# A change to a kernel

A Trainium2 kernel in raw Bass. Each change is traced through the code before it is run; then its result is given, and at the end why.

## The inputs

From the reference program:

~~~python
kernel_name = 'mk_cond_seq_d2_seqx_r2_52c14e'
~~~

The reference program's inputs, by name, type and shape:

~~~text
x: float32 [8, 512, 512]
cond_1024: float32 [8, 512]
L0_cond_g1: float32 [512]
L0_cond_w_ada1: float32 [1024, 512]
L0_cond_b_ada1: float32 [1024]
L0_cond_w_qkv: float32 [1536, 512]
L0_cond_b_qkv: float32 [1536]
L0_cond_w_proj: float32 [512, 512]
L0_cond_b_proj: float32 [512]
L0_cond_g2: float32 [512]
L0_cond_w_ada2: float32 [1024, 512]
L0_cond_b_ada2: float32 [1024]
L0_cond_w_fc1: float32 [2048, 512]
L0_cond_b_fc1: float32 [2048]
L0_cond_w_fc2: float32 [512, 2048]
L0_cond_b_fc2: float32 [512]
L1_cond_norm1_w: float32 [512]
L1_cond_film1_w: float32 [512, 1024]
L1_cond_film1_b: float32 [1024]
L1_cond_q_w: float32 [512, 512]
L1_cond_q_b: float32 [512]
L1_cond_k_w: float32 [512, 512]
L1_cond_k_b: float32 [512]
L1_cond_v_w: float32 [512, 512]
L1_cond_v_b: float32 [512]
L1_cond_proj_w: float32 [512, 512]
L1_cond_proj_b: float32 [512]
L1_cond_norm2_w: float32 [512]
L1_cond_film2_w: float32 [512, 1024]
L1_cond_film2_b: float32 [1024]
L1_cond_mlp_w1: float32 [512, 2048]
L1_cond_mlp_b1: float32 [2048]
L1_cond_mlp_w2: float32 [2048, 512]
L1_cond_mlp_b2: float32 [512]
~~~

## The kernel

This version passes the check below. Parts that the changes do not touch are left out, as marked.

~~~python
from contextlib import ExitStack
import concourse.bass as bass
from concourse import mybir
import numpy as np
ALU = mybir.AluOpType
ACT = mybir.ActivationFunctionType
AX = mybir.AxisListType
F32 = mybir.dt.float32
BF16 = mybir.dt.bfloat16
FP8 = mybir.dt.float8e4
P = 128
B, T, D, H = 8, 512, 512, 16
HD = D // H
FF = 4 * D
TT = T // P
KC = D // P
# ... lines 17 to 25 left out
N_BIAS = 36
# ... lines 27 to 31 left out
VALUE = 2 * HD + 2
# ... lines 33 to 37 left out
    def __init__(self, sem, per, start=0):
        self.sem, self.per, self.start = sem, per, start
# ... lines 40 to 47 left out
def slots():
    return [(c, n) for c in range(KC + 1) for n in range(HEADS + (LEAD if c == 0 else 0))]
# ... lines 50 to 58 left out
def later(at, n):
    return divmod(at[0] * HEADS + at[1] + n, HEADS)
def place(*entries):
    table = {}
    for at, job in entries:
        table.setdefault(at, []).append(job)
    return table
VALUES_AT = {later((c + 1, 4 * j), VALUE_LAG[c]): c * G + j for c in range(KC) for j in range(G)}
COPY_AT = {later(at, COPY_LAG): h for at, h in VALUES_AT.items()}
HEAD_AT = {later(at, READ_LAG): h for at, h in VALUES_AT.items()}
# ... lines 69 to 71 left out
NORM_AT = ((1, 14), (1, 15), (2, 0), (2, 1))
SQUARE_AT = ((1, 6), (1, 8), (1, 10), (1, 12))
PT_AT, PT_READ = (((0, 3), (0, 10), (0, 15)), ((0, 3), (0, 12), (0, 15)))
# ... lines 75 to 93 stand in the diff
        RAMP_PE.setdefault(at, []).extend([("total", w)] if m == 0 else [])
# ... lines 95 to 100 stand in the diff
LOW_AT = {(0, 17): 0, (1, 11): 1, (2, 11): 2, (3, 13): 3}
LOW_DVE = [e for e in range(KC * HEADS) if e >= FIRST_DVE]
LOW_POOL = [e for e in range(KC * HEADS) if e not in LOW_DVE]
def count_to(tiles, e):
    return sum(1 for n in tiles if n <= e)
def block0_jobs():
    jobs = []
    turn = [0]
    def general(name):
        jobs.append((name, turn[0] % 4))
# ... lines 111 to 119 left out
    turn[0] = 0
# ... lines 121 to 156 left out
def two_blocks(nc, a, out):
# ... lines 158 to 162 left out
    with ExitStack() as ctx:
# ... lines 164 to 169 left out
        memory = sb("memory", [P, MEMORY])
# ... lines 171 to 191 left out
        ident, ones = fp32(P), fp32(P)
# ... lines 193 to 196 left out
        bias_cols = fp32(N_BIAS)
# ... lines 198 to 212 left out
        stack_w = memory[:, stack_at:top[0]]
        x0, y = fp32(TT, D), fp32(TT, D)
        y_int, xq = bf16(TT, D), bf16(KC, T)
        values = bf16(TT, H, VALUE)
# ... lines 217 to 226 left out
        x1, y1 = fp32(TT, D), fp32(TT, D)
# ... lines 228 to 238 left out
        banks = ctx.enter_context(nc.psum_tensor("banks", [P, 8, 512], F32))
# ... lines 240 to 254 left out
        x_in = signal("x_in", 16 * TT)
        ada_in = signal("ada_in", 32)
        film_in = signal("film_in", 1)
        sq0 = signal("sq0", 8)
# ... lines 259 to 315 left out
        prep = {name: sem(f"prep_{name}") for name in (
            "const", "abs", "total", "ternary", "turned", "read", "chain", "cond", "cond_turned",
            "cond_copied", "emb", "emb_done", "rows_out", "film_turned", "film_copied", "bias_turned",
            "bias_copied", "split_high", "split_low", "ones_rows", "scales_ready", "join_full",
            "join_hi", "join_small", "joined")}
        join_free = [sem(f"join_free{n}") for n in range(2)]
        join_in = [sem(f"join_in{n}") for n in range(4)]
        loaded = {name: sem(f"loaded_{name}") for name in (
            "ada1", "ada2", "qkv", "proj", "fc1", "fc2", "film1", "film2", "cond", "rows", "cols")}
        row_in = [sem(f"row_in{e}") for e in range(4)]
# ... lines 326 to 329 left out
        block = ctx.enter_context(nc.Block())
        acts_w = memory[:, first_act:first_act + 8192]
        ring_w = ring_top_w
# ... lines 333 to 339 stand in the diff
        WEIGHTS = {"ada1": (big, ada_w[0], 2 * D, D, 4), "qkv": (acts_w[:, 0:6144], w0_qkv, 3 * D, D, 0),
                   "proj": (acts_w[:, 6144:8192], w0_proj, D, D, 1), "ada2": (ring_w[:, 0:4096], ada_w[1], 2 * D, D, 5),
                   "fc1": (acts_w, w0_fc1, FF, D, 2), "fc2": (ring_w, w0_fc2, D, FF, 3)}
        EARLY, LATE = ("ada1", "qkv"), ("proj", "ada2", "fc1", "fc2")
        CHUNKS = {w: rows * cols // (P * KC * D) for w, (_, _, rows, cols, _) in WEIGHTS.items()}
        def chunk(w, n):
            stage, dst, _, cols, _ = WEIGHTS[w]
# ... lines 347 to 349 left out
            for q in range(4):
                k, r = (q, 4 * n) if cols == D else (4 * n + q, 0)
                turns.append(([part[:, m, q * P:(q + 1) * P] for m in range(4)], dst[:, k, r * P:(r + 4) * P]))
            return part, turns
        parts_of = {w: 2 if CHUNKS[w] > 2 else 1 for w in WEIGHTS}
        abs_done, tern_done, col = {}, {}, 0
        abs_cols = {}
        for w in EARLY + LATE:
# ... lines 358 to 404 stand in the diff
            sp.wait_ge(prep["turned"], 4 * CHUNKS["ada1"])
            load_film(sp, 2)
# ... lines 407 to 419 stand in the diff
            eng.dma_start(stage.rearrange("p (r c) -> p r c", c=cols), src).then_inc(loaded[w], 16)
        def load_film(sp, e):
            sp.dma_start(film_w[e], a[f"L1_cond_film{e - 1}_w"].rearrange("(k p) n -> p k n", p=P)
                         ).then_inc(loaded[f"film{e - 1}"], 16)
        def store_ada(sp, e):
            sp.wait_ge(prep["emb_done"], EMB_ORDER.index(e) + 1)
            sp.dma_start(ada_d[:, e * 2 * D:(e + 1) * 2 * D], rows2[e].rearrange("p k n -> p (k n)")
                         ).then_inc(prep["rows_out"], 16)
# ... lines 428 to 430 left out
        def load_ada(sp, rows, i, n):
            row = rows[i, n * 2 * D:(n + 1) * 2 * D]
            sp.dma_start(ada.rearrange("p a n -> p (a n)"), row.partition_broadcast(P)).then_inc(ada_in.sem, 16)
# ... lines 434 to 451 left out
        def split_low(pool, n):
            pool.wait_ge(prep["split_high"], n + 1)
            pool.tensor_tensor(ring[:, n % UNITS, KC * D:2 * KC * D], pieces[n % 2],
                               ring[:, n % UNITS, 0:KC * D], ALU.subtract).then_inc(prep["split_low"], 1)
        def load_plain(act):
            names = ("L1_cond_q_w", "L1_cond_k_w", "L1_cond_v_w", "L1_cond_proj_w")
            for n, name in enumerate(names):
                act.dma_start(plain[n], a[name].rearrange("(k p) n -> p k n", p=P)).then_inc(join_in[n], 16)
        def join_take(pe, n):
# ... lines 461 to 471 stand in the diff
                mm.then_inc(prep["join_full"], 1)
        def join_product(pe, left, right, first, rows=range(KC)):
            for n in range(2):
                pe.wait_ge(join_free[n], first // 2)
            if first == JOIN_VP:
                pe.wait_ge(join_in[3], 16)
            for m in rows:
                b = join_take(pe, first + m)
                for k in range(KC):
# ... lines 481 to 494 stand in the diff
            mm.then_inc(prep["join_full"], 1)
        def join_value_bias(pe):
            b = join_take(pe, VALUE_BIAS)
# ... lines 498 to 509 stand in the diff
            for m in rows:
                act.wait_ge(prep["join_full"], first + m + 1)
                act.activation(joined[u][:, m * D:(m + 1) * D], banks[:, 6 + m % 2], ACT.Copy
                               ).then_inc(prep["join_hi"], 1)
        def join_low(dve, u, first, rows=range(KC)):
            for m in rows:
                dve.wait_ge(prep["join_hi"], KC * u + m + 1)
                dve.tensor_tensor(joined[u][:, (KC + m) * D:(KC + m + 1) * D], banks[:, 6 + m % 2],
                                  joined[u][:, m * D:(m + 1) * D], ALU.subtract).then_inc(join_free[m % 2], 1)
        def store_joined(act, u, first):
            for n in range(2):
                act.wait_ge(join_free[n], first // 2 + 2)
            act.dma_start(weights_d[u], joined[u]).then_inc(joined_out, 16)
        def join_rows(dve):
            dve.wait_ge(prep["bias_copied"], 1)
            dve.tensor_tensor(bq_times_bk, bias_cols[:, 8:12], bias_cols[:, 12:16], ALU.mult
                              ).then_inc(prep["join_small"], 1)
            for k in range(KC):
                dve.tensor_scalar(value_rows[:, k], ones, bias_cols[:, 16 + k:17 + k], None, ALU.mult
                                  ).then_inc(prep["join_small"], 1)
        def read_small(dve):
            b = 6 + SMALL % 2
            dve.wait_ge(prep["join_full"], SMALL + 1)
# ... lines 533 to 538 left out
            dve.wait_ge(prep["join_full"], VALUE_BIAS + 1)
            dve.tensor_tensor(bias_row[:, BP1], banks[:, 6 + VALUE_BIAS % 2], bias_row[:, BP1], ALU.add
                              ).then_inc(prep["joined"], 1)
        def magnitudes(act, w, part):
            stage, _, rows, cols, _ = WEIGHTS[w]
            first, end = abs_cols[w]
            n = rows * cols // P // (end - first)
            act.wait_ge(loaded[w], 16)
            if first + part > 0:
                act.wait_ge(prep["abs"], first + part)
            dump = (w0_fc2 if w in ("fc1", "fc2") else w0_fc1).rearrange("p k n -> p (k n)").bitcast(BF16)
            act.activation(dump[:, 0:n], stage[:, part * n:(part + 1) * n], ACT.Abs,
                           accum_out=abs_w[:, first + part:first + part + 1]).then_inc(prep["abs"], 1)
        def read_early(act, w):
            at = 4 * tern_done[w]
            for n in range(CHUNKS[w]):
                for _, dst in chunk(w, n)[1]:
                    act.wait_ge(prep["turned"], at + 1)
                    act.activation(dst, banks[:, at % 4], ACT.Identity, bias=-MAGIC, saturate=False
                                   ).then_inc(prep["read"], 1)
                    at += 1
        def read_late(act, w, n, pair):
            for q in pair:
                _, dst = chunk(w, n)[1][q]
                job = late_no["turn", w, n, q]
                act.wait_ge(prep["join_full"], job + 1)
                act.activation(dst, banks[:, 6 + job % 2], ACT.Identity, bias=-MAGIC, saturate=False
# ... lines 566 to 575 stand in the diff
            pool.memset(ones, 1.0).then_inc(prep["const"], 1)
            pool.memset(half_neg, -0.5).then_inc(prep["const"], 1)
            pool.memset(rms_eps, RMS_EPS).then_inc(prep["const"], 1)
            pool.wait_ge(prep["const"], 4)
            pool.affine_select(out=ident, in_=ident, compare_op=ALU.not_equal, fill=1.0, base=0,
                               pattern=[[-1, P]], channel_multiplier=1).then_inc(prep["const"], 1)
            pool.wait_ge(prep["const"], 5)
            pool.tensor_scalar(ident_bf, ident, 1.0, None, ALU.mult).then_inc(prep["const"], 1)
            pool.wait_ge(prep["const"], 6)
        def ones_below_keys(pool, last, n):
            pool.wait_ge(last.sem, last(0, 2))
# ... lines 587 to 593 stand in the diff
        def chain(dve, ins):
            links[0] += 1
            ins.then_inc(prep["chain"], 1)
            dve.wait_ge(prep["chain"], links[0])
        cond_cols = [cond_small[0:B, n:n + 1] for n in range(12)]
        def prep_vector(dve):
# ... lines 600 to 610 left out
            dve.tensor_copy(cond_qT.rearrange("p k b -> p (k b)"),
                            banks[:, 5, 0:KC * B // 2].bitcast(BF16)).then_inc(prep["cond_copied"], 1)
            dve.wait_ge(prep["cond_turned"], 2)
            dve.tensor_copy(cond_T.rearrange("p k b -> p (k b)"), banks[:, 6, 0:KC * B]
                            ).then_inc(prep["cond_copied"], 1)
            dve.wait_ge(prep["bias_turned"], 1)
            dve.tensor_copy(bias_cols, banks[:, 7, 0:N_BIAS]).then_inc(prep["bias_copied"], 1)
# ... lines 618 to 628 stand in the diff
                b = (5, 6)
            else:
# ... lines 631 to 640 stand in the diff
                chain(dve, dve.tensor_scalar(cond_cols[e], cond_cols[8], dequant[0:B, 4 + e:5 + e], None, ALU.mult))
            for h, dst in enumerate((gain, shift)):
                bias = crow[e][:, h * D:(h + 1) * D]
                if e < 2:
                    op = dve.scalar_tensor_tensor(out=dst, in0=banks[0:B, b[h]], scalar=cond_cols[e], in1=bias,
                                                  op0=ALU.mult, op1=ALU.add)
                else:
                    op = dve.tensor_tensor(dst, banks[0:B, b[h]], bias, ALU.add)
                chain(dve, op)
            dve.scalar_tensor_tensor(out=gain, in0=gain, scalar=1.0, in1=crow[e][:, 2 * D:3 * D],
                                     op0=ALU.add, op1=ALU.mult).then_inc(prep["emb_done"], 1)
            dve.wait_ge(prep["emb_done"], EMB_ORDER.index(e) + 1)
            if e > 0:
                for h in range(2):
                    dve.sem_inc(join_free[(job + h) % 2], 1)
        def mean(dve, w):
            _, _, rows, cols, which = WEIGHTS[w]
            m = mean_w[:, which:which + 1]
            if w in EARLY:
                n = EARLY.index(w)
                dve.wait_ge(prep["total"], n + 1)
                total = banks[:, 4, n:n + 1]
            else:
                job = late_no["total", w]
                dve.wait_ge(prep["join_full"], job + 1)
                total = banks[:, 6 + job % 2, 0:1]
            chain(dve, dve.tensor_scalar(m, total, 1.0 / (rows * cols), Q_EPS, ALU.mult, ALU.max))
            if w not in EARLY:
                dve.sem_inc(join_free[job % 2], 1)
            chain(dve, dve.reciprocal(inv_w[:, which:which + 1], m))
            chain(dve, dve.tensor_scalar(dequant[:, which:which + 1], m, 1.0 / QMAX, None, ALU.mult))
        def ternary(dve, w, n):
            which = WEIGHTS[w][4]
            part, _ = chunk(w, n)
            dve.wait_ge(loaded[w], 16)
            chain(dve, dve.tensor_scalar(part, part, inv_w[:, which:which + 1], 1.0, ALU.mult, ALU.min))
            dve.tensor_scalar(part, part, -1.0, MAGIC, ALU.max, ALU.add).then_inc(prep["ternary"], 1)
        def copy_film(dve, e):
            job = late_no["film", e]
            dve.wait_ge(prep["join_full"], job + 1)
            dve.tensor_copy(film_cols[:, 2 * (e - 2):2 * (e - 2) + 2].rearrange("p a k b -> p (a k b)"),
                            banks[:, 6 + job % 2, 0:2 * KC * B]).then_inc(join_free[job % 2], 1)
        def total(pe, w):
            first, end = abs_cols[w]
            pe.wait_ge(prep["abs"], end)
            if w in EARLY:
                n = EARLY.index(w)
                out, sem_ = banks[:, 4, n:n + 1], prep["total"]
            else:
                out, sem_ = banks[:, join_take(pe, late_no["total", w]), 0:1], prep["join_full"]
# ... lines 691 to 693 left out
        def turn_early(pe, w):
            at = 4 * tern_done[w]
            for n in range(CHUNKS[w]):
                pe.wait_ge(prep["ternary"], tern_done[w] + n + 1)
                for rows, _ in chunk(w, n)[1]:
                    if at >= 4:
                        pe.wait_ge(prep["read"], at - 3)
# ... lines 701 to 704 left out
        def turn_late(pe, w, n, pair):
            pe.wait_ge(prep["ternary"], tern_done[w] + n + 1)
            for q in pair:
# ... lines 708 to 711 left out
                mm.then_inc(prep["join_full"], 1)
        def condition(pe, e):
            if e == 0:
                pe.wait_ge(prep["read"], 4 * CHUNKS["ada1"])
            elif e == 1:
                job = late_no["turn", "ada2", CHUNKS["ada2"] - 1, 3]
                for n in range(2):
                    pe.wait_ge(join_free[n], (job + 2 - n) // 2)
            else:
                pe.wait_ge(loaded[f"film{e - 1}"], 16)
            for h in range(2):
                b = 5 + h if e == 0 else join_take(pe, late_no["emb", e, h])
                for k in range(KC):
                    left = cond_qT[:, k] if e < 2 else cond_T[:, k]
                    right = (ada_w[e] if e < 2 else film_w[e])[:, k, h * D:(h + 1) * D]
                    mm = pe.matmul(banks[0:B, b], left, right, start=(k == 0), stop=(k == KC - 1))
                if e > 0 or h == 1:
                    mm.then_inc(prep["emb" if e == 0 else "join_full"], 1)
        def turn_film(pe, e):
            pe.wait_ge(prep["emb_done"], EMB_ORDER.index(e) + 1)
            b = join_take(pe, late_no["film", e])
            for n in range(2):
                for k in range(KC):
                    at = (n * KC + k) * B
                    mm = pe.transpose(banks[:, b, at:at + B], rows2[e][:, n, k * P:(k + 1) * P], ident[0:B, 0:B])
            mm.then_inc(prep["join_full"], 1)
            pe.wait_ge(prep["join_full"], late_no["film", e] + 1)
            pe.sem_inc(prep["film_turned"], 1)
        def prep_tensor(pe):
# ... lines 741 to 743 left out
            for k in range(KC):
                mm = pe.transpose(turned_c[:, k], cond_i[:, k * P:(k + 1) * P], ident_bf[0:B, 0:B])
            mm.then_inc(prep["cond_turned"], 1)
            for k in range(KC):
                mm = pe.transpose(banks[:, 6, k * B:(k + 1) * B], cond_c[:, k * P:(k + 1) * P],
                                  ident[0:B, 0:B])
            mm.then_inc(prep["cond_turned"], 1)
            pe.wait_ge(loaded["cols"], 80)
            pe.transpose(banks[:, 7, 0:N_BIAS], bias_stage, ident[0:N_BIAS, 0:N_BIAS]
                         ).then_inc(prep["bias_turned"], 1)
# ... lines 754 to 765 stand in the diff
                    act.wait_ge(x_in.sem, x_in(i, 16 * TT))
                    if j is not None:
                        act.wait_ge(handed.sem, handed(j, t + 1))
                    act.activation(x0[:, t], x_next[:, t], ACT.Square, scale=float(D) ** -0.5,
                                   accum_out=ss0[:, a, t:t + 1]).then_inc(sq0.sem, 1)
                else:
                    done(act, plan0, ("proj", t), i)
                    act.activation(y[:, t], x0[:, t], ACT.Square, scale=float(D) ** -0.5,
                                   accum_out=ss0[:, a, t:t + 1]).then_inc(sq0.sem, 1)
        def rstd_of0(pool, i, a):
            pool.wait_ge(sq0.sem, sq0(i, TT * (a + 1)))
# ... lines 777 to 885 left out
        def qk_high(act, i, c, parts="qk"):
            for a, name in enumerate("qk"):
# ... lines 888 to 892 left out
                act.activation(part_hi[:, a], qk_f[:, a], ACT.Identity,
                               bias=bias_cols[:, a * KC + c:a * KC + c + 1]).then_inc(hi_ok.sem, 1)
# ... lines 895 to 926 left out
        def value_high(act, i, t):
            done(act, plan0, ("v", t), i)
            act.activation(values[:, t, :, 0:HD], by_head(y[:, t]), ACT.Copy).then_inc(v_hi.sem, 1)
# ... lines 930 to 1007 left out
        def read_head(dve, i, h):
            b = ready(dve, plan0, ("o", h), i)
            _, low, total, out = head_parts(h)
            dve.wait_ge(o_copied.sem, o_copied(i, h + 1))
            dve.reciprocal(sum_inv[:, :, h], total).then_inc(o_small.sem, 1)
# ... lines 1013 to 1099 left out
        def block0_out(dve, i, t):
            b = ready(dve, plan0, ("fc2", t), i)
            dve.wait_ge(x0_bias.sem, x0_bias(i, TT + t + 1))
            dve.scalar_tensor_tensor(out=x0[:, t], in0=banks[:, b], scalar=h_deq[:, t:t + 1],
                                     in1=x0[:, t], op0=ALU.mult, op1=ALU.add).then_inc(free[b].sem, 1)
        def hand_over(act, i, j, t):
# ... lines 1106 to 1108 left out
            act.activation(x1[:, t], x0[:, t], ACT.Copy).then_inc(handed.sem, 1)
# ... lines 1110 to 1142 left out
        def norm1_first(dve, i):
            dve.wait_ge(rstd1_ok.sem, rstd1_ok(i, 2))
            for t in range(TT):
                dve.tensor_scalar(y[:, t], x0[:, t], rstd1[:, 0, t:t + 1], None, ALU.mult).then_inc(y1_ok.sem, 1)
        def norm1_last(act, i, t):
            act.wait_ge(rstd1_ok.sem, rstd1_ok(i, 4))
            act.activation(y1[:, t], x1[:, t], ACT.Copy, scale=rstd1[:, 1, t:t + 1]).then_inc(y1_ok.sem, 1)
        def turned_job(a, c):
            return ((plan0, ("turn1", c)), (plan1, ("hT", c)))[a]
        def residual_bias1(pool, i, a, t):
# ... lines 1153 to 1157 left out
            pool.tensor_tensor(x1[:, t], x1[:, t], row, ALU.add).then_inc(x1_bias.sem, 1)
# ... lines 1159 to 1284 left out
        def proj_add1(dve, i, t):
# ... lines 1286 to 1288 left out
            dve.scalar_tensor_tensor(out=x1[:, t], in0=banks[:, b], scalar=suminv1[:, t:t + 1],
                                     in1=x1[:, t], op0=ALU.mult, op1=ALU.add).then_inc(free[b].sem, 1)
# ... lines 1291 to 1299 left out
        def gelu_1(act, i, g, m):
# ... lines 1301 to 1304 left out
            act.activation(wide[:, f % 2], banks[:, b], ACT.Gelu,
                           bias=bias_cols[:, 20 + f:21 + f]).then_inc(free[b].sem, 1)
# ... lines 1307 to 1324 left out
        def fc2_add1(dve, i, g, t):
# ... lines 1326 to 1331 left out
            dst = y1 if g >= 2 else x1
            dve.tensor_tensor(dst[:, t], banks[:, b], src[:, t], ALU.add).then_inc(free[b].sem, 1)
        def store_out(sp, i, t):
            done(sp, plan1, ("fc2", 3, t), i)
            sp.dma_start(out_d[i, :, t], y1[:, t]).then_inc(out_done.sem, 16)
# ... lines 1337 to 1352 left out
        def _(sp):
            prep_sync(sp)
            def units(j, first, end):
                if j is not None:
                    for n in range(first, end):
                        load_unit(sp, j, n)
            def both(i, j, ahead):
                units(j, 2, 3)
# ... lines 1361 to 1369 stand in the diff
                units(j, 3, 4)
                if i is not None:
                    spill_parts(sp, i, 2)
# ... lines 1373 to 1379 left out
                    if j is None:
                        sp.wait_ge(prep["rows_out"], 32)
# ... lines 1382 to 1406 left out
            sp.wait_ge(out_done.sem, out_done(B, 0))
# ... lines 1408 to 1458 left out
        def _(act):
            prep_scalar(act)
            def highs1(j, jobs):
                if j is not None:
                    for name, *at in jobs:
# ... lines 1464 to 1477 left out
                        elif name == "film":
                            film_high(act, j, 1, *at)
            def split(j, *pieces_):
                if j is None:
                    for n in pieces_:
                        split_high(act, n)
            def ramp(j, steps):
                if j is None:
                    for name, w, *n in steps:
                        if name == "abs":
# ... lines 1488 to 1493 stand in the diff
                            load_ternary(act, "fc1")
                        elif w == "fc2":
                            act.wait_ge(prep["rows_out"], 32)
                            load_ternary(act, "fc2")
                        elif w == "plain":
# ... lines 1499 to 1510 stand in the diff
                        store_joined(act, QK_W, JOIN_QK)
                    elif step == "turn v":
                        read_weight_act(act, turned_v, TURN_V)
                    elif step == "vp first":
                        join_high(act, VP_W, JOIN_VP, (0, 1))
                    elif step == "vp last":
                        join_high(act, VP_W, JOIN_VP, (2, 3))
                        store_joined(act, VP_W, JOIN_VP)
            def both(i, j):
# ... lines 1520 to 1540 left out
                for c, n in slots():
# ... lines 1542 to 1549 left out
                    highs1(j, ACT_AT.get((c, n), []))
                    if i is not None and (c, n) in HIGH_AT:
                        max_high(act, i, HIGH_AT[c, n])
                if i is not None:
# ... lines 1554 to 1566 stand in the diff
                    squares0(act, i, 1)
                split(j, 2)
                join(j, "qk")
                split(j, 3)
# ... lines 1571 to 1609 left out
        def _(dve):
            prep_vector(dve)
            def lows1(j, jobs):
                if j is not None:
                    for name, *at in jobs:
# ... lines 1615 to 1627 left out
                        elif name == "fc2":
# ... lines 1629 to 1631 left out
            def ramp(j, steps):
                if j is None:
                    for name, *at in steps:
                        if name == "mean":
                            mean(dve, *at)
                        elif name == "tern":
# ... lines 1638 to 1651 stand in the diff
                    elif step == "vp first":
# ... lines 1653 to 1658 stand in the diff
                if i is not None:
                    gain0(dve, i, 0)
                lows1(j, Q[0:1])
# ... lines 1662 to 1668 left out
                lows1(j, Q[2:3])
                if i is not None:
# ... lines 1671 to 1685 stand in the diff
                    qk_scale(dve, i, 0)
                lows1(j, V[3:4])
# ... lines 1688 to 1714 left out
                if i is not None:
                    prob_low(dve, i, KC * HEADS - 1, lo_dve)
                    for (c, _), h in HEAD_AT.items():
                        if c > KC:
                            read_head(dve, i, h)
                    divide0(dve, i)
# ... lines 1721 to 1731 stand in the diff
                    scales0(dve, i, 1, 1)
                lows1(j, M[4:6])
# ... lines 1734 to 1792 left out
        def _(pe):
            prep_tensor(pe)
            pe.wait_ge(prep["ones_rows"], 2)
            def products1(j, jobs):
                if j is not None:
                    for name, *at in jobs:
# ... lines 1799 to 1808 left out
                        elif name == "proj":
                            proj1(pe, j, *at)
                        elif name == "fc1":
                            fc1_1(pe, j, *at)
                        elif name == "fc2":
                            fc2_1(pe, j, *at)
                        elif name == "turn":
# ... lines 1816 to 1833 stand in the diff
            def ramp(j, steps):
                if j is None:
                    for name, w, *n in steps:
                        if name == "total":
                            total(pe, w)
                        elif name == "turn":
# ... lines 1840 to 1865 stand in the diff
                        continue
                    if (c, n) in LATE_QK:
                        part, late = LATE_QK[c, n]
                        qk_product(pe, i, late, part)
                    ramp(j, RAMP_PE.get((c, n), []))
# ... lines 1871 to 1878 left out
                products1(j, M[M_IN:2])
                if i is not None:
# ... lines 1881 to 1888 stand in the diff
                    proj0(pe, i)
                join(j, "qk")
# ... lines 1891 to 1893 left out
                for t, (m0, m1, m2, m3) in enumerate(CUTS):
# ... lines 1895 to 1931 left out
~~~

## The check

Each version is built for the chip and then run in the instruction-level simulator with its race detector on. The run must end, and the outputs must be finite and agree with the reference within bounds. A version can fail by a data race, a semaphore race, a deadlock, NaN or inf, wrong values, a read of memory that it has not written, or a refusal by the build. The simulator fills memory that was never written with NaN and refuses most reads of bytes that still belong to an earlier tile.

## Change 1, to the kernel above

~~~diff
--- before.py
+++ after.py
@@ -75,19 +75,20 @@
 S_AT = ((0, 4), (0, 9))
 PROJ_AT, PROJ_READ = (((0, 16), (0, 21), (1, 0), (1, 5)), ((0, 15), (0, 19), (0, 23), (1, 5)))
 FIRST, SECOND = (0, 1), (2, 3)
-RAMP_DVE = {(0, 0): [("mean", "proj"), ("tern", "proj", 0)], (0, 4): [("mean", "ada2"), ("tern", "ada2", 0)],
-            (0, 9): [("tern", "ada2", 1)], (0, 16): [("embed", 1)]}
-RAMP_PE = {(0, 0): [("total", "proj")], (0, 2): [("turn", "proj", 0, FIRST)], (0, 4): [("turn", "proj", 0, SECOND)],
-           (0, 5): [("total", "ada2")], (0, 7): [("turn", "ada2", 0, FIRST)], (0, 9): [("turn", "ada2", 0, SECOND)],
-           (0, 12): [("turn", "ada2", 1, FIRST)], (0, 14): [("turn", "ada2", 1, SECOND)], (0, 16): [("emb", 1)]}
-RAMP_ACT = {(0, 0): [("abs", "proj", 0), ("abs", "ada2", 0)], (0, 2): [("read", "proj", 0, FIRST)],
-            (0, 4): [("read", "proj", 0, SECOND), ("load", "fc1")], (0, 7): [("read", "ada2", 0, FIRST)],
-            (0, 8): [("read", "ada2", 0, SECOND)], (0, 12): [("read", "ada2", 1, FIRST)],
-            (0, 13): [("read", "ada2", 1, SECOND)], (0, 17): [("store", "ada2")],
-            (0, 22): [("load", "fc2")],
-            (0, 20): [("abs", "fc1", 0), ("abs", "fc1", 1)], (1, 8): [("abs", "fc2", 0), ("abs", "fc2", 1)],
-            (2, 9): [("load", "plain")]}
-LATE_TURNS = {"fc1": ((1, 0), (1, 6), (1, 12), (2, 2)), "fc2": ((2, 8), (2, 14), (3, 4), (3, 10))}
+RAMP_DVE = {(0, 0): [("embed", 3), ("mean", "proj"), ("tern", "proj", 0)], (0, 2): [("film", 3)],
+            (0, 6): [("embed", 2)], (0, 8): [("film", 2)], (0, 9): [("mean", "ada2"), ("tern", "ada2", 0)],
+            (0, 13): [("tern", "ada2", 1)], (0, 19): [("embed", 1)]}
+RAMP_PE = {(0, 0): [("total", "proj")], (0, 1): [("film", 3)], (0, 2): [("turn", "proj", 0, FIRST)],
+           (0, 4): [("turn", "proj", 0, SECOND)], (0, 5): [("emb", 2)], (0, 8): [("film", 2)],
+           (0, 9): [("total", "ada2")], (0, 11): [("turn", "ada2", 0, FIRST)], (0, 13): [("turn", "ada2", 0, SECOND)],
+           (0, 15): [("turn", "ada2", 1, FIRST)], (0, 17): [("turn", "ada2", 1, SECOND)], (0, 19): [("emb", 1)]}
+RAMP_ACT = {(0, 0): [("abs", "proj", 0)], (0, 2): [("read", "proj", 0, FIRST)],
+            (0, 4): [("read", "proj", 0, SECOND), ("load", "fc1"), ("abs", "ada2", 0)],
+            (0, 8): [("read", "ada2", 0, FIRST)], (0, 12): [("read", "ada2", 0, SECOND)],
+            (0, 15): [("read", "ada2", 1, FIRST)], (0, 17): [("read", "ada2", 1, SECOND)],
+            (0, 20): [("store", "ada2")], (0, 23): [("abs", "fc1", 0), ("abs", "fc1", 1)], (1, 2): [("load", "fc2")],
+            (2, 0): [("abs", "fc2", 0), ("abs", "fc2", 1)], (2, 10): [("load", "plain")]}
+LATE_TURNS = {"fc1": ((1, 2), (1, 8), (1, 14), (2, 4)), "fc2": ((2, 10), (3, 0), (3, 6), (3, 12))}
 for w, firsts in LATE_TURNS.items():
     for m, at in enumerate(firsts):
         RAMP_DVE.setdefault(at, []).extend(([("mean", w)] if m == 0 else []) + [("tern", w, m)])
@@ -95,6 +96,11 @@
         for pair, n in ((FIRST, 2), (SECOND, 4)):
             RAMP_PE.setdefault(later(at, n), []).append(("turn", w, m, pair))
             RAMP_ACT.setdefault(later(at, n + 1), []).append(("read", w, m, pair))
+for w, at in (("q", (4, 2)), ("k", (4, 6))):
+    for n, pair in ((0, (0, 1)), (2, (2, 3))):
+        RAMP_PE.setdefault(later(at, n), []).append(("weight", w, pair))
+        RAMP_ACT.setdefault(later(at, n + 1), []).append(("weight", w, pair[:1]))
+        RAMP_DVE.setdefault(later(at, n + 1), []).append(("weight", w, pair[1:]))
 SPLIT_LOW_AT = (0, 1, 7, 8, 16, 17, 18, 19)
 MAX_AT = {(0, 19): 0, (1, 8): 1, (2, 10): 2, (3, 10): 3}
 HIGH_AT = {(0, 17): 0, (1, 9): 1, (2, 10): 2, (3, 9): 3}
@@ -333,7 +339,7 @@
         xy_w = ring_w[:, 4096:8192]
         q_words, k_words = stack_w[:, 0:3072], stack_w[:, 3072:6144]
         wide_w = wide.rearrange("p a n -> p (a n)")
-        values_w = values.rearrange("p t h n -> p (t h n)").bitcast(F32)
+        x0_w = x0.rearrange("p t d -> p (t d)")
         ada_w = [w.bitcast(FP8).rearrange("p (k n) -> p k n", k=KC) for w in (q_words[:, 0:1024], wide_w)]
         cond_T = fp32(KC, B)
         cond_qT = bf16(KC, B)
@@ -358,47 +364,46 @@
             abs_cols[w] = (col, col + parts_of[w])
             col += parts_of[w]
             tern_done[w] = sum(CHUNKS[u] for u in (EARLY + LATE)[:(EARLY + LATE).index(w)])
-        late_jobs = [("emb", 3, 0), ("emb", 3, 1), ("film", 3), ("emb", 2, 0), ("emb", 2, 1), ("film", 2)]
-        for w in LATE:
-            late_jobs += [("total", w)] + [("turn", w, n, q) for n in range(CHUNKS[w]) for q in range(4)]
-            if w == "ada2":
-                late_jobs += [("emb", 1, 0), ("emb", 1, 1)]
+        late_jobs = []
+        for job in [("emb", 3)] + [step for at in slots() for step in RAMP_PE.get(at, [])]:
+            if job[0] == "emb":
+                late_jobs += [(*job, 0), (*job, 1)]
+            elif job[0] == "turn":
+                late_jobs += [(*job[:3], q) for q in job[3]]
+            elif job[0] != "weight":
+                late_jobs.append(job)
         late_no = {job: n for n, job in enumerate(late_jobs)}
         FIRST_JOIN = len(late_jobs)
         EMB_ORDER = (0, 3, 2, 1)
-        crow = {0: q_words[0:B, 1024:2560], 3: values_w[0:B, 0:1536], 2: q_words[0:B, 1024:2560], 1: xy_w[0:B, 0:1536]}
-        rows2 = {e: (xy_w[0:B, 2048:3072] if e == 1 else k_words[0:B, 1024:2048]).rearrange("p (k n) -> p k n", k=2)
-                 for e in range(4)}
+        crow = {0: q_words[0:B, 1024:2560], 3: x0_w[0:B, 0:1536], 2: xy_w[0:B, 0:1536], 1: xy_w[0:B, 2560:4096]}
+        rows2 = {0: k_words[0:B, 1024:2048], 3: k_words[0:B, 2048:3072], 2: xy_w[0:B, 1536:2560], 1: ring_w[0:B, 0:1024]}
+        rows2 = {e: v.rearrange("p (k n) -> p k n", k=2) for e, v in rows2.items()}
         film_w = {2: big.rearrange("p (k n) -> p k n", k=KC), 3: xy_w.rearrange("p (k n) -> p k n", k=KC)}
         cond_c, cond_m = wide[0:B, 0], wide[0:B, 1]
         cond_i = max_hi[0:B]
         bias_stage = scale_bc[0:N_BIAS, 0:P]
-        pieces = [x1.rearrange("p t d -> p (t d)"), y1.rearrange("p t d -> p (t d)")]
+        pieces = [stack_w[:, n * 2048:(n + 1) * 2048] for n in range(2)]
         N_PIECES = N_UNITS - W1_W
         plain_w = [acts_w[:, n * 2048:(n + 1) * 2048] for n in range(4)]
         plain = [w.rearrange("p (k n) -> p k n", k=KC) for w in plain_w]
-        turned_q, turned_k = (stack_w[:, n * 2048:(n + 1) * 2048].rearrange("p (k n) -> p k n", k=KC) for n in range(2))
+        turned_q, turned_k = (xy_w[:, n * 2048:(n + 1) * 2048].rearrange("p (k n) -> p k n", k=KC) for n in range(2))
         turned_v = plain[0]
         joined = {QK_W: plain_w[1].bitcast(BF16), VP_W: stack_w[:, 4096:6144].bitcast(BF16)}
         value_rows = wide_w[:, 0:KC * P].rearrange("p (k n) -> p k n", k=KC)
-        TURN_Q, TURN_K, JOIN_QK, TURN_V, JOIN_VP, SMALL, VALUE_BIAS = (FIRST_JOIN + n for n in (0, 4, 8, 12, 16, 20, 21))
+        small_rows = plain_w[2][0:1, 0:2 * D].rearrange("p (k n) -> p k n", k=2)
+        TURN_Q, TURN_K, JOIN_QK, TURN_V, JOIN_VP, ROWS, SMALL, VALUE_BIAS = (
+            FIRST_JOIN + n for n in (0, 4, 8, 12, 16, 20, 22, 23))
         def prep_sync(sp):
             sp.dma_start(cond_c, a["cond_1024"]).then_inc(loaded["cond"], 16)
-            def load_rows(e):
-                b_name, g_name = (("L0_cond_b_ada1", "L0_cond_g1"), ("L0_cond_b_ada2", "L0_cond_g2"),
-                                  ("L1_cond_film1_b", "L1_cond_norm1_w"),
-                                  ("L1_cond_film2_b", "L1_cond_norm2_w"))[e]
-                sp.dma_start(crow[e][:, 0:2 * D], a[b_name].partition_broadcast(B)).then_inc(row_in[e], 16)
-                sp.dma_start(crow[e][:, 2 * D:3 * D], a[g_name].partition_broadcast(B)).then_inc(row_in[e], 16)
             load_ternary(sp, "ada1")
             for r, name, n in ((0, "L0_cond_b_qkv", 8), (8, "L1_cond_q_b", 4), (12, "L1_cond_k_b", 4),
                                (16, "L1_cond_v_b", 4), (20, "L1_cond_mlp_b1", 16)):
                 sp.dma_start(bias_stage[r:r + n], a[name][0:n * P].rearrange("(r p) -> r p", p=P)
                              ).then_inc(loaded["cols"], 16)
-            load_rows(0)
+            load_rows(sp, 0)
             load_x(sp, x_d, 0)
             load_ternary(sp, "qkv")
-            load_rows(3)
+            load_rows(sp, 3)
             load_film(sp, 3)
             load_ternary(sp, "proj")
             load_ternary(sp, "ada2")
@@ -407,13 +412,16 @@
             store_ada(sp, 0)
             sp.wait_ge(prep["rows_out"], 16)
             load_ada(sp, ada_d, 0, 0)
-            load_rows(2)
             for k, src in enumerate((a["L0_cond_b_qkv"][2 * D:3 * D], a["L0_cond_b_proj"], a["L0_cond_b_fc2"],
                                      a["L1_cond_proj_b"], a["L1_cond_mlp_b2"])):
                 sp.dma_start(bias_row[:, k], src.partition_broadcast(P)).then_inc(loaded["rows"], 16)
             sp.dma_start(bias_fc1, a["L0_cond_b_fc1"].partition_broadcast(P)).then_inc(out_done.sem, 16)
-            sp.wait_ge(prep["join_full"], late_no["film", 3])
-            load_rows(1)
+        def load_rows(sp, e):
+            b_name, g_name = (("L0_cond_b_ada1", "L0_cond_g1"), ("L0_cond_b_ada2", "L0_cond_g2"),
+                              ("L1_cond_film1_b", "L1_cond_norm1_w"),
+                              ("L1_cond_film2_b", "L1_cond_norm2_w"))[e]
+            sp.dma_start(crow[e][:, 0:2 * D], a[b_name].partition_broadcast(B)).then_inc(row_in[e], 16)
+            sp.dma_start(crow[e][:, 2 * D:3 * D], a[g_name].partition_broadcast(B)).then_inc(row_in[e], 16)
         def load_ternary(eng, w):
             stage, _, _, cols, _ = WEIGHTS[w]
             src = a["L0_cond_w_" + w].rearrange("(r p) c -> p r c", p=P)
@@ -461,11 +469,9 @@
             if n >= 2:
                 pe.wait_ge(join_free[n % 2], n // 2)
             return 6 + n % 2
-        def turn_weight(pe, which, first):
+        def turn_weight(pe, which, dst, first, ks=range(KC)):
             pe.wait_ge(join_in[which], 16)
-            if first == TURN_V:
-                pe.wait_ge(prep["join_full"], TURN_K)
-            for k in range(KC):
+            for k in ks:
                 b = join_take(pe, first + k)
                 for m in range(KC):
                     mm = pe.transpose(banks[:, b, m * P:(m + 1) * P], plain[which][:, m, k * P:(k + 1) * P], ident)
@@ -481,14 +487,26 @@
                     mm = pe.matmul(banks[:, b], left[:, k, m * P:(m + 1) * P], right[:, k],
                                    start=(k == 0), stop=(k == KC - 1))
                 mm.then_inc(prep["join_full"], 1)
+        def join_small_rows(pe):
+            for n, (right, first) in enumerate(((turned_k, 8), (turned_q, 12))):
+                b = join_take(pe, ROWS + n)
+                for k in range(KC):
+                    mm = pe.matmul(banks[0:1, b], bias_cols[:, first + k:first + k + 1], right[:, k],
+                                   start=(k == 0), stop=(k == KC - 1))
+                mm.then_inc(prep["join_full"], 1)
+        def read_small_rows(dve):
+            for n in range(2):
+                dve.wait_ge(prep["join_full"], ROWS + n + 1)
+                dve.tensor_copy(small_rows[:, n], banks[0:1, 6 + (ROWS + n) % 2]
+                                ).then_inc(join_free[(ROWS + n) % 2], 1)
         def join_small(pe):
             pe.wait_ge(prep["join_small"], 1 + KC)
             b = join_take(pe, SMALL)
-            for n, (left, first) in enumerate(((turned_k, 8), (turned_q, 12))):
+            for n in range(2):
+                pe.wait_ge(join_free[(ROWS + n) % 2], (ROWS + n) // 2 + 1)
                 for m in range(KC):
-                    for k in range(KC):
-                        pe.matmul(banks[:, b, 4 * n + m:4 * n + m + 1], left[:, k, m * P:(m + 1) * P],
-                                  bias_cols[:, first + k:first + k + 1], start=(k == 0), stop=(k == KC - 1))
+                    pe.transpose(banks[:, b, 4 * n + m:4 * n + m + 1], small_rows[:, n, m * P:(m + 1) * P],
+                                 ident[0:1, 0:1])
             for k in range(KC):
                 mm = pe.matmul(banks[:, b, 8:9], ones, bq_times_bk[:, k:k + 1], start=(k == 0),
                                stop=(k == KC - 1))
@@ -498,12 +516,13 @@
             for k in range(KC):
                 mm = pe.matmul(banks[:, b], value_rows[:, k], plain[3][:, k], start=(k == 0), stop=(k == KC - 1))
             mm.then_inc(prep["join_full"], 1)
-        def read_weight_act(act, dst, first):
-            for k in (0, 2):
+        weight_turns = {"q": (0, turned_q, TURN_Q), "k": (1, turned_k, TURN_K), "v": (2, turned_v, TURN_V)}
+        def read_weight_act(act, dst, first, ks=(0, 2)):
+            for k in ks:
                 act.wait_ge(prep["join_full"], first + k + 1)
                 act.activation(dst[:, k], banks[:, 6], ACT.Copy).then_inc(join_free[0], 1)
-        def read_weight_dve(dve, dst, first):
-            for k in (1, 3):
+        def read_weight_dve(dve, dst, first, ks=(1, 3)):
+            for k in ks:
                 dve.wait_ge(prep["join_full"], first + k + 1)
                 dve.tensor_copy(dst[:, k], banks[:, 7]).then_inc(join_free[1], 1)
         def join_high(act, u, first, rows=range(KC)):
@@ -566,10 +585,10 @@
                                ).then_inc(join_free[job % 2], 1)
         def prep_scalar(act):
             magnitudes(act, "ada1", 0)
+            squares0(act, 0, 0)
+            read_early(act, "ada1")
             magnitudes(act, "qkv", 0)
             magnitudes(act, "qkv", 1)
-            read_early(act, "ada1")
-            squares0(act, 0, 0)
             read_early(act, "qkv")
         def prep_low(pool):
             pool.memset(ident, 0.0).then_inc(prep["const"], 1)
@@ -587,7 +606,6 @@
             pool.memset(k_stack[STACK:STACK + MAX_ROWS], 1.0).then_inc(prep["ones_rows"], 1)
             pool.wait_ge(prep["ones_rows"], n)
         def ones_beside_values(pool):
-            pool.wait_ge(prep["emb_done"], 2)
             pool.memset(values[:, :, :, HD:LOW], 1.0).then_inc(prep["ones_rows"], 1)
             pool.wait_ge(prep["ones_rows"], 2)
         links = [0]
@@ -618,11 +636,10 @@
             mean(dve, "ada1")
             ternary(dve, "ada1", 0)
             ternary(dve, "ada1", 1)
+            embed(dve, 0)
             mean(dve, "qkv")
-            ternary(dve, "qkv", 0)
-            ternary(dve, "qkv", 1)
-            embed(dve, 0)
-            ternary(dve, "qkv", 2)
+            for n in range(CHUNKS["qkv"]):
+                ternary(dve, "qkv", n)
         def embed(dve, e):
             if e == 0:
                 dve.wait_ge(prep["emb"], 1)
@@ -631,10 +648,6 @@
                 job = late_no["emb", e, 0]
                 dve.wait_ge(prep["join_full"], job + 2)
                 b = (6 + job % 2, 6 + (job + 1) % 2)
-            if e == 3:
-                dve.wait_ge(prep["rows_out"], 16)
-            if e == 2:
-                dve.wait_ge(prep["film_turned"], 1)
             dve.wait_ge(row_in[e], 32)
             gain, shift = rows2[e][:, 0], rows2[e][:, 1]
             if e < 2:
@@ -754,12 +767,11 @@
             pe.wait_ge(prep["cond_copied"], 2)
             total(pe, "ada1")
             turn_early(pe, "ada1")
+            condition(pe, 0)
             total(pe, "qkv")
-            condition(pe, 0)
             turn_early(pe, "qkv")
             pe.wait_ge(prep["emb_done"], 1)
             pe.wait_ge(prep["bias_copied"], 1)
-            condition(pe, 3)
         def squares0(act, i, a, j=None):
             for t in range(TT):
                 if a == 0:
@@ -1361,9 +1373,12 @@
                 if i is not None:
                     for c in range(2):
                         spill_parts(sp, i, c)
-                        if j is None and c == 1:
-                            sp.wait_ge(prep["film_turned"], 2)
                         stack_parts(sp, i, c)
+                    if j is None:
+                        sp.wait_ge(prep["join_full"], late_no["emb", 3, 1] + 1)
+                        load_rows(sp, 2)
+                        load_rows(sp, 1)
+                        sp.wait_ge(prep["film_turned"], 1)
                     if j is not None:
                         sp.wait_ge(y_full.sem, y_full(i, TT))
                         load_ada(sp, ada_d, i, 1)
@@ -1488,6 +1503,8 @@
                             magnitudes(act, w, *n)
                         elif name == "read":
                             read_late(act, w, *n)
+                        elif name == "weight":
+                            read_weight_act(act, *weight_turns[w][1:], *n)
                         elif name == "store":
                             store_ada(act, 1)
                         elif w == "fc1":
@@ -1499,12 +1516,9 @@
                             load_plain(act)
             def join(j, step):
                 if j is None:
-                    if step == "turn q":
+                    if step == "pieces":
                         load_piece(act, 0)
                         load_piece(act, 1)
-                        read_weight_act(act, turned_q, TURN_Q)
-                    elif step == "turn k":
-                        read_weight_act(act, turned_k, TURN_K)
                     elif step == "qk":
                         join_high(act, QK_W, JOIN_QK)
                     elif step == "qk store":
@@ -1554,13 +1568,11 @@
                     for (c, _), h in COPY_AT.items():
                         if c > KC:
                             copy_head(act, i, h)
-                join(j, "turn q")
-                join(j, "turn k")
-                split(j, 0)
+                join(j, "pieces")
                 highs1(j, M[0:6])
                 if i is not None:
                     round0(act, i, 1)
-                split(j, 1)
+                split(j, 0, 1)
                 highs1(j, M[6:8])
                 if i is not None:
                     copy_xq(act, i, 1)
@@ -1638,14 +1650,13 @@
                             ternary(dve, *at)
                         elif name == "embed":
                             embed(dve, *at)
+                        elif name == "film":
+                            copy_film(dve, *at)
+                        elif name == "weight":
+                            read_weight_dve(dve, *weight_turns[at[0]][1:], at[1])
             def join(j, step):
                 if j is None:
-                    if step == "turn q":
-                        join_rows(dve)
-                        read_weight_dve(dve, turned_q, TURN_Q)
-                    elif step == "turn k":
-                        read_weight_dve(dve, turned_k, TURN_K)
-                    elif step in ("qk 0", "qk 1", "qk 2", "qk 3"):
+                    if step in ("qk 0", "qk 1", "qk 2", "qk 3"):
                         join_low(dve, QK_W, JOIN_QK, (int(step[3]),))
                     elif step == "turn v":
                         read_weight_dve(dve, turned_v, TURN_V)
@@ -1653,6 +1664,7 @@
                         join_low(dve, VP_W, JOIN_VP, (0, 1))
                     elif step == "vp last":
                         join_low(dve, VP_W, JOIN_VP, (2, 3))
+                        read_small_rows(dve)
                     elif step == "small":
                         read_small(dve)
             def both(i, j):
@@ -1671,15 +1683,10 @@
                     amax0(dve, i, 0, (2, 3))
                     scales0(dve, i, 0, 0)
                 lows1(j, Q[3:4] + V[0:1])
-                if j is None:
-                    embed(dve, 3)
                 if i is not None:
                     whole0(dve, i, 0)
                     diagonals(dve, i)
                 if j is None:
-                    copy_film(dve, 3)
-                    embed(dve, 2)
-                    copy_film(dve, 2)
                     dve.wait_ge(loaded["rows"], 80)
                 lows1(j, V[1:3])
                 if i is not None:
@@ -1721,11 +1728,10 @@
                 lows1(j, M[0:2])
                 if j is None:
                     dve.wait_ge(out_done.sem, out_done.start)
-                join(j, "turn q")
+                    join_rows(dve)
                 lows1(j, M[2:3])
                 if i is not None:
                     amax0(dve, i, 1, (0, 1))
-                join(j, "turn k")
                 lows1(j, M[3:4])
                 if i is not None:
                     amax0(dve, i, 1, (2, 3))
@@ -1816,18 +1822,15 @@
                             turn_y1(pe, j, 1, at)
             def join(j, step):
                 if j is None:
-                    if step == "turn q":
-                        turn_weight(pe, 0, TURN_Q)
-                    elif step == "turn k":
-                        turn_weight(pe, 1, TURN_K)
-                    elif step == "qk":
+                    if step == "qk":
                         join_product(pe, turned_q, turned_k, JOIN_QK)
                     elif step == "turn v":
-                        turn_weight(pe, 2, TURN_V)
+                        turn_weight(pe, *weight_turns["v"])
                     elif step == "vp first":
                         join_product(pe, turned_v, plain[3], JOIN_VP, (0, 1))
                     elif step == "vp last":
                         join_product(pe, turned_v, plain[3], JOIN_VP, (2, 3))
+                        join_small_rows(pe)
                     elif step == "small":
                         join_small(pe)
                         join_value_bias(pe)
@@ -1840,26 +1843,27 @@
                             turn_late(pe, w, *n)
                         elif name == "emb":
                             condition(pe, w)
+                        elif name == "film":
+                            turn_film(pe, w)
+                        elif name == "weight":
+                            turn_weight(pe, *weight_turns[w], *n)
             def both(i, j):
                 products1(j, Q + V[0:2])
                 if i is not None:
                     turn_xq(pe, i, 0)
                     spread_scales(pe, i)
-                if j is None:
-                    turn_film(pe, 3)
-                    condition(pe, 2)
                 products1(j, V[2:3])
                 if i is not None:
                     qk_product(pe, i, 0)
                 products1(j, V[3:4])
                 if i is not None:
                     qk_product(pe, i, 1)
-                if j is None:
-                    turn_film(pe, 2)
                 products1(j, [("r",), ("s", 0)])
                 if i is not None:
                     v_product(pe, i)
                 products1(j, [("s", 1), ("pT", 0)])
+                if j is None:
+                    condition(pe, 3)
                 for c, n in slots():
                     products1(j, PE_AT.get((c, n), []))
                     if i is None:
@@ -1881,8 +1885,6 @@
                     for (c, _), h in VALUES_AT.items():
                         if c > KC:
                             weigh_values(pe, i, h)
-                join(j, "turn q")
-                join(j, "turn k")
                 products1(j, M[max(M_IN, 2):8])
                 if i is not None:
                     turn_xq(pe, i, 1)
~~~

### Trace

1. Hunks in order.
- Ramp tables: embed, film, turn, read and abs steps move between slots, and q/k weight turns are added at (4,2) and (4,6).
- `values_w` is replaced by `x0_w`.
- `late_jobs` is now built from `RAMP_PE`.
- `crow`, `rows2`, `pieces` and `turned_q/k` get new homes. `small_rows` and the `ROWS` jobs are new.
- `prep_sync`: `load_rows` becomes a shared function, and rows 2 and 1 load later.
- `turn_weight` takes a `ks` argument, and its TURN_V wait is gone.
- `join_small_rows` and `read_small_rows` are new, and `join_small` now transposes.
- `prep_scalar`: `squares0` moves forward.
- `ones_beside_values` loses its `emb_done` wait.
- `prep_vector` and `prep_tensor` run embed/condition 0 earlier.
- `embed` loses its `rows_out` and `film_turned` waits.
- SP `both`: the `film_turned, 2` wait is replaced by the row loads and `film_turned, 1`.
- ACT, DVE and PE `join`/`ramp`/`both` are rewired to match.

2. Job numbering. Chunks: proj 1, ada2 2, fc1 4, fc2 4, so there are 11·4 = 44 turn jobs. Adding 4 totals, 6 emb and 2 film jobs gives `FIRST_JOIN` = 56, which is even. `read_weight_act` reads bank 6 for k = 0, 2 and `read_weight_dve` reads bank 7 for k = 1, 3. Job 56 maps to 6 + 56 % 2 = 6, as needed. `emb 3` is job 0/1 and is issued by `condition(pe, 3)` before the slots, which matches the list's seed entry.

3. Do the late slots fit? The last fc2 turn starts at (3,12), and its read is at later(…, 5) = (4,1). The q turns are at (4,2) and (4,4), the k turns at (4,6) and (4,8), with the last read at (4,9). `slots()` runs c to KC = 4 with `HEADS` per row after row 0, so these slots are visited if HEADS = 16, which the sums use.

4. ROWS jobs are 76 and 77, SMALL is 78, VALUE_BIAS is 79. `join_take(78)` waits for `join_free[0]` ≥ 39. The loop in `join_small` waits for 76//2+1 = 39 on bank 6 and 77//2+1 = 39 on bank 7. `read_small_rows` supplies exactly those increments after its copies. The new `pe.transpose` is fp32 from partition 0, with `ident[0:1, 0:1]`, into PSUM, so it is legal. `small_rows` lies in `plain_w[2]`, whose last reader is the v turn. DVE's wait for job 76 orders that reader first.

5. Does the removed `if first == TURN_V: pe.wait_ge(prep["join_full"], TURN_K)` matter? `turned_v` is `plain[0]`, the q source. Its writers wait for `join_full` ≥ TURN_V + k + 1, which includes every q turn on PE. That closes it.

6. `rows2[3]` is `k_words[0:B, 2048:3072]`, and `rows2[0]` is 1024:2048. If each stack buffer is 1024 words, of the `stack_parts` calls only `stack_parts(…, 2)` writes buffer 2. SP has by then passed `sp.wait_ge(prep["film_turned"], 1)`, so the film 3 transposes are done. Row 0 was stored and waited for by `sp.wait_ge(prep["rows_out"], 16)`. The exact stack layout is left out.

7. `crow[2]`, `crow[1]` and `rows2[2]` share `xy_w` with `film_w[3]`. The two loads follow `sp.wait_ge(prep["join_full"], late_no["emb", 3, 1] + 1)`, so the matmuls that read film 3 are finished. The ranges 0:1536, 1536:2560 and 2560:4096 are disjoint. `rows2[1]` is ring_w 0:1024, the ada2 stage. `embed(1)` waits for the emb 1 jobs, which come after every ada2 turn. fc2 loads only after `rows_out` reaches 32.

8. `crow[3]` is now `x0_w[0:B, 0:1536]`. Who else writes x0 early? `squares0(act, 0, 0)` takes the branch `a == 0` and executes `act.activation(x0[:, t], x_next[:, t], ACT.Square, ...)` for t = 0..3. Its elementwise output is a dump over words 512t to 512t+511 of all 128 partitions. So t = 0, 1, 2 cover words 0:1536 of partitions 0 to 7, exactly the bytes of `crow[3]`.

9. Is there an order between the dump and the row DMAs? SP issues `load_x(sp, x_d, 0)`, `load_ternary(sp, "qkv")`, then `load_rows(sp, 3)`. `load_ternary` is stage, src and one `dma_start`, with no wait. `load_rows` is two `dma_start` calls, with no wait. The first printed wait on this path is `sp.wait_ge(prep["turned"], 4 * CHUNKS["ada1"])`, after the film, proj and ada2 loads. So SP never waits on `sq0` before it issues the rows.

10. From the other side, ACT waits for `loaded["ada1"]` in `magnitudes`, then for `x_in` at `x_in(0, 16 * TT)`. Neither counts the row DMAs, which signal `row_in[3]`. Only `embed(3)` on DVE waits for that. Could sharing one SP queue with the x load give the order? ACT starting after x landed says nothing about a later DMA, and the Trainium skill's DMA page says that two DMAs through the same engine are not ordered without the completion semaphore. Thus the row DMA write of `crow[3]` and the ACT write of x0 are unordered writes to the same bytes.

11. Could a left-out line close it? `load_x`'s body is unseen. A wait on `sq0` before its own DMA for i = 0 would block the squares themselves, and one after it would serve no earlier reader. In the passing version row 3 lay in `values_w`, which no square touches. `ones_beside_values` was then held by `pool.wait_ge(prep["emb_done"], 2)`. The move freed the values memset, but x0 got no matching wait.

12. Consequence in values: if a square lands after the rows, `embed(3)` reads squares of x as the film 2 bias and norm weight. If the rows land after the squares, the numbers are right, because the dump itself is unused. The race exists either way.

13. Remaining places. `pieces` moves to stack words 0:4096, clear of joined VP at 4096:6144. `load_piece`'s waits are left out. `turned_q/k` sit in `xy_w`, and their writes follow the fc2 turns through `join_full`. Whether the ring units written by `split(j, 0, 1)` reach `xy_w` while the joins still read it depends on left-out layout. Order for a deadlock: PE runs condition 3 before the slots, DVE embeds 3 at (0,0), and PE turns film 3 at (0,1). No cycle appears. Embed 2 waits for `row_in[2]`, which SP loads after emb 3 and before it waits for film 3.

14. Weighing: the x0 overlap in steps 8 to 10 is in the start-up code, has no ordering line on any schedule, and comes before anything that uses the rows. Wrong film values would be only its later and conditional effect. The expected first failure is a data race between the `crow[3]` row loads and the `squares0` dump.

Verdict before the run: it fails with a data race (chance of passing: 6 in 100).

### Result

The version failed with a data race.

~~~text
RaceCondition: Single-core race (core 0)
WRITE(memory) without proper synchronization with prior op WRITE(memory) that updates row_in3 to 16, but this WRITE only waited on row_in3 >= 0. The prior op is SDMA packets on HWDGE queue of SP (qSPDynamicHW) engines 0,1,2,3,4,5,6,7 (#14 on engine 0).
Prior Instruction I-66 :  SP DMACopy out=[dt.float32@memory_set+29722:[[53184, 8], [1, 1024]]] in=[dt.float32@in_L1_cond_film2_b_set:[[0, 8], [1, 1024]]] queue=qSPDynamicHW mode=Copy oob_is_err=True cce_op=AluOpType.bypass single_packet=False ant_dge_precooked=True  update:S[row_in3]+=16
Current Instruction I-1028 : ACT Activation wait:S[x_in]>=64 out=[dt.float32@memory_set+29722:[[53184, 128], [1, 512]], dt.float32@memory_set+52314:[[53184, 128], [1, 1]]] in=[dt.float32@memory_set+39514:[[53184, 128], [1, 512]], 0, 0.04419417382415922, 0] func=ActivationFunctionType.Square  update:S[sq0]++1
~~~

## Trying a fix

Steps 8 to 10 found this fault: prior I-66 is the `crow[3]` load of `L1_cond_film2_b`, current I-1028 the first square; both start at `memory_set+29722`. A repair must order the row loads after all four squares; SP can wait for `sq0` and keep the new home.

~~~diff
--- before.py
+++ after.py
@@ -404,5 +404,4 @@
             load_x(sp, x_d, 0)
             load_ternary(sp, "qkv")
-            load_rows(sp, 3)
             load_film(sp, 3)
             load_ternary(sp, "proj")
@@ -410,4 +409,6 @@
             sp.wait_ge(prep["turned"], 4 * CHUNKS["ada1"])
             load_film(sp, 2)
+            sp.wait_ge(sq0.sem, sq0(0, TT))
+            load_rows(sp, 3)
             store_ada(sp, 0)
             sp.wait_ge(prep["rows_out"], 16)
~~~

The wait counts all four squares, whose only loads, `ada1` and x, are issued earlier, so no cycle arises. Later `sq0` increments come from ACT after the counted ones. `embed(3)` still waits for both row loads. The main risk is a left-out first residual write of `x0`, likely on Pool, that could reach the rows before `embed(3)` has read them; reused ring or stack bytes may hide another fault. Chance of passing: 62 in 100.

The patched version passed the check.

The run confirms the repair in the simulator; the patched version was not run on a chip. It cures the fault and gives up only the early issue of row 3. "A repair must order the row loads after all four squares" is too strong: t = 0, 1, 2 cover `crow[3]`, and another home would do too. The forecast's "residual write of `x0`" guessed at left-out lines; the check reported no such fault.

## Why change 1 failed

Two writes to the same bytes need an order between them, as the message shows. The Trainium skill's DMA page adds that only the full completion semaphore shows that a DMA has landed. Before the change `crow[3]` lay in `values_w`, which these squares do not write. A chip could be harmed as well: a square landing after the rows leaves squares of x where `embed(3)` reads the bias and norm weight (not run).

The trace in hindsight. The verdict was right. Steps 8 to 10 decided it. The recount gives 44 + 4 + 6 + 2 = 56 late jobs, ROWS at 76 and 77, and SMALL at 78, with waits of 39.

Step 11 rested on the left-out body of `load_x`; the message settles that nothing there ordered the pair. Step 3 took HEADS = 16, and steps 6 and 13 left the stack layout, the waits of `load_piece` and the ring units open. The patched version keeps those parts and passes, so the check finds no fault there. The trace named no firm second fault.

To carry over. When a staging buffer moves into memory that an instruction also uses as a discarded elementwise output, count that output as a write, and look for an order, by one wait or through a chain of them, between it and the DMA that fills the buffer. Where the output is meant to come later, it must also come after the last read of the buffer.
